# A change to a kernel

A Trainium2 kernel in raw Bass. Each change is traced through the code before it is run; then its result is given, and at the end why.

## The inputs

From the reference program:

~~~python
kernel_name = 'mk_adaln_attn_ffn_d1_seqx_r8_04c0f9'
~~~

The reference program's inputs, by name, type and shape:

~~~text
x: float32 [8, 128, 128]
itok_B_0_63: int32 [8]
condB_zX: float32 [8]
condB_zY: float32 [8]
condB_zR: float32 [8]
L0_cond_W: float32 [64, 128, 128]
L0_cond_b: float32 [64, 128]
L0_attn_Wq: float32 [128, 128]
L0_attn_bq: float32 [128]
L0_attn_Wk: float32 [128, 128]
L0_attn_bk: float32 [128]
L0_attn_Wv: float32 [128, 128]
L0_attn_bv: float32 [128]
L0_attn_Wo: float32 [128, 128]
L0_attn_bo: float32 [128]
L0_attn_Wq_lsr: float32 [16, 8, 32]
L0_attn_Wk_lsr: float32 [16, 8, 32]
L0_ffn_Wg: float32 [128, 8]
L0_ffn_W1: float32 [8, 128, 256]
L0_ffn_W2: float32 [8, 128, 256]
L0_ffn_W3: float32 [8, 256, 128]
~~~

## The kernel

This version passes the check below. Parts that the changes do not touch are left out, as marked.

~~~python
import concourse.bass as bass
from concourse import mybir
from contextlib import ExitStack
def adaln_attention_reaction_moe(
    nc: bass.Bass,
    x: bass.AP,
    category: bass.AP,
    coef_x: bass.AP,
    coef_y: bass.AP,
    coef_r: bass.AP,
    cond_w: bass.AP,
    cond_b: bass.AP,
    wq: bass.AP,
    bq: bass.AP,
    wk: bass.AP,
    bk: bass.AP,
    wv: bass.AP,
    bv: bass.AP,
    wo: bass.AP,
    bo: bass.AP,
    wq_lsr: bass.AP,
    wk_lsr: bass.AP,
# ... lines 23 to 27 left out
):
# ... lines 29 to 33 left out
    ALU = mybir.AluOpType
    ACT = mybir.ActivationFunctionType
    AX = mybir.AxisListType.X
    B, T, D = x.shape
    CATS = cond_w.shape[0]
    H, DH, RANK = wq_lsr.shape
    E, _, HID = w1.shape
    PAIRS = B // 2
    HALF = B // 2
    QR = 4
    QC = H // QR
    SLOTS = 2 * E
    GROUPS = 2 * QR
    PARTS = 3
    STACK = PARTS * PARTS * DH
    SCALE = float(RANK) ** -0.5
    MASKED = -1e30
    assert D == T == H * DH == 128 and HID == 256 and B == 8 and QC == 4
    ctx = ExitStack()
    with ctx:
        def sb(name, shape, dt=F32):
            return ctx.enter_context(nc.sbuf_tensor(name, shape, dt))
        def pb(name):
            return ctx.enter_context(nc.psum_tensor(name, [128, 512], F32))
        def sem(name):
            return ctx.enter_context(nc.semaphore(name))
        def stack_of(p, i):
            return stack[:, i, :, :] if p == 1 else stack_kept[:, p - 2, i, :, :]
        def group_at(f, s, ahead):
            n = (s + 9) // 2
            if s % 2 == 0 or (n >= GROUPS and not ahead):
                return None
            return (f + 1, n) if n < GROUPS else (f + 2, n - GROUPS)
        def tail_bank(p, s):
            if isinstance(p, int) and p == 0 and s < SLOTS - 1:
                return ps_y[s % 2][:, 0:2 * T]
            return ps_s[(s // 2 + s % 2 + 1) % 2][:, 0:2 * T]
        def uv_bank(f, s):
            ring = ps_uv + [ps_t, ps_m] if isinstance(f, int) and f == PAIRS - 1 else ps_uv
            return ring[s % len(ring)]
        def hidden_of(f, s):
            ring = [hidden[:, 0, :, :], hidden[:, 1, :, :]]
            if isinstance(f, int) and f == PAIRS - 1:
                ring += [y_nat[:, :, :], yT[:, :, :]]
            return ring[s % len(ring)]
        def silu_of(f, s):
            ring = [silu_u[:, 0, :], silu_u[:, 1, :]]
            if isinstance(f, int) and f == PAIRS - 1:
                ring.append(du_part[:, :, :].rearrange("h b t -> h (b t)"))
            return ring[s % len(ring)]
        def later(p):
            return not isinstance(p, int) or p > 0
        x_nat = sb("x_nat", [T, B, D])
        cond_w_sb = sb("cond_w_sb", [D, B, D])
        cond_b_sb = sb("cond_b_sb", [CATS, D])
        proj_w = sb("proj_w", [128, 3, D])
        wk_nat = sb("wk_nat", [128, D])
# ... lines 91 to 99 left out
        ident = sb("ident", [128, 128])
# ... lines 101 to 108 left out
        proj_wT = sb("proj_wT", [D, 3, 128])
        lsrT = sb("lsrT", [RANK, 2, 128])
        fold = sb("fold", [128, 128])
        wkT = sb("wkT", [D, 128])
        bk_fold = sb("bk_fold", [128, 1])
# ... lines 114 to 120 left out
        hT = sb("hT", [D, B, T])
# ... lines 122 to 130 left out
        coef_p = sb("coef_p", [T, 4, 2])
# ... lines 132 to 139 left out
        x1 = sb("x1", [T, 2, D + 2])
        side_sum = sb("side_sum", [T, 2, D])
        react = sb("react", [T, 2, D])
        react_x = sb("react_x", [T, 2, D])
# ... lines 144 to 163 left out
        q_trip = nc.dram_tensor("q_trip", [PAIRS, PARTS, DH, H, 2 * T], BF16).ap()
        k_trip = nc.dram_tensor("k_trip", [PAIRS, 2 * PARTS - 1, DH, H, 2 * T], BF16).ap()
        ps_uv = [pb("ps_uv0"), pb("ps_uv1")]
        ps_s = [pb("ps_s0"), pb("ps_s1")]
        ps_t = pb("ps_t")
        ps_y = [pb("ps_y0"), pb("ps_y1")]
        ps_m = pb("ps_m")
# ... lines 171 to 190 left out
        proj_tr = sem("proj_tr")
        proj_cp = sem("proj_cp")
# ... lines 193 to 203 left out
        cb_cp = sem("cb_cp")
# ... lines 205 to 209 left out
        xT_cp = sem("xT_cp")
# ... lines 211 to 213 left out
        q_cp = sem("q_cp")
        k_mm = sem("k_mm")
        k_cp = sem("k_cp")
# ... lines 217 to 243 left out
        coef_staged = sem("coef_staged")
        k_masked = sem("k_masked")
        react_done = sem("react_done")
        rx_done = sem("rx_done")
# ... lines 248 to 272 left out
        def _(sp):
            def gather_weights(half):
                for b in range(HALF * half, HALF * half + HALF):
                    cat = sp.value_load(cat_row[0:1, b:b + 1], min_val=0, max_val=CATS - 1)
                    sp.dma_start(cond_w_sb[:, b, :], cond_w[bass.ds(cat, 1), :, :].rearrange("a d h -> (a d) h"))\
                      .then_inc(in_cond_w[b], 16)
# ... lines 279 to 295 left out
            def stage_stack(f, b):
                sp.dma_start(stack[:, :, :, T * b:T * b + T],
                             stack_kept[:, bass.ds(f, 1), :, :, T * b:T * b + T]
                             .rearrange("k p i h t -> k (p i) h t")).then_inc(stack_in[b], 16)
            def store(f):
                sp.wait_ge(acc_done, E * f + E)
                sp.dma_start(out[bass.ds(2 * f, 2)].rearrange("b t d -> t b d"), result[:, :, :])\
                  .then_inc(out_done, 16)
            sp.dma_start(cat_row[:, :], category.rearrange("(a b) -> a b", a=1)).then_inc(in_cat, 16)
            sp.dma_start(x_nat[:, 0:HALF, :], x[0:HALF].rearrange("b t d -> t b d")).then_inc(in_x[0], 16)
            sp.wait_ge(in_cat, 16)
            gather_weights(0)
            sp.dma_start(x_nat[:, HALF:B, :], x[HALF:B].rearrange("b t d -> t b d")).then_inc(in_x[1], 16)
            gather_weights(1)
            for i, w in enumerate((w1, w2)):
# ... lines 311 to 327 left out
        def _(pool):
            pool.memset(ident[:, :], 0.0).then_inc(c_id, 1)
            pool.wait_ge(c_id, 1)
            pool.affine_select(out=ident[:, :], in_=ident[:, :], compare_op=ALU.not_equal, fill=1.0,
# ... lines 332 to 355 left out
            def second_difference():
                pool.memset(stencil[:, :], 0.0).then_inc(c_stencil, 1)
                for n, (first, size, base, value) in enumerate(
                        [(0, T, 0, -2.0), (0, T, 1, 1.0), (0, T, -1, 1.0), (0, 1, -1, 2.0), (T - 1, 1, 2 - T, 2.0)]):
                    pool.wait_ge(c_stencil, n + 1)
                    cells = stencil[:, first:first + size]
                    pool.affine_select(out=cells, in_=cells, compare_op=ALU.not_equal, fill=value,
                                       base=base, pattern=[[-1, size]], channel_multiplier=1).then_inc(c_stencil, 1)
            def rests(p):
                pool.wait_ge(part_cp[0], p)
                if p > 1:
                    pool.wait_ge(part_cp[2], p - 1)
                pool.tensor_tensor(qk_rest[:, :, :], qk_all[:, p, :, :], qk_parts[:, p, 0, :, :], ALU.subtract)\
                    .then_inc(rest_done, 1)
                pool.wait_ge(part_cp[1], p)
                pool.tensor_tensor(qk_parts[:, p, 2, :, :], qk_rest[:, :, :], qk_parts[:, p, 1, :, :],
                                   ALU.subtract).then_inc(part_cp[2], 1)
            def stage_values(p, b):
                pool.wait_ge(av_done, GROUPS * p - GROUPS + QR * (b + 1))
                pool.tensor_copy(
                    v_pad[:, QC * b:QC * b + QC, :].rearrange("j c (r x) -> j c r x", x=32 + DH)[:, :, :, 0:DH],
                    v_all[:, bass.ds(p, 1), b, :].rearrange("j p (c r d) -> j (p c) r d", c=QC, r=QR))\
                    .then_inc(v_staged, 1)
            def diffusion_terms(p):
                pool.wait_ge(x1_edges, p + 1)
                pool.tensor_tensor(side_sum[:, :, :], x1[:, :, 0:D], x1[:, :, 2:D + 2], ALU.add)\
                    .then_inc(side_done, 1)
                for b in range(2):
                    last = pool.tensor_scalar(react[:, b, :], x1[:, b, 1:D + 1], coef_p[:, 2, b:b + 1],
                                              coef_p[:, 3, b:b + 1], ALU.mult, ALU.add)
                last.then_inc(react_done, 1)
                pool.wait_ge(react_done, p + 1)
                pool.tensor_tensor(react_x[:, :, :], react[:, :, :], x1[:, :, 1:D + 1], ALU.mult)\
                    .then_inc(rx_done, 1)
            def place_gates(f):
                if later(f):
                    pool.wait_ge(acc_done, E * f)
                pool.wait_ge(gate2_done, 2 * f + 2)
                pool.wait_ge(compared, f + 1)
                pool.tensor_tensor(pick[:, :, :, :].rearrange("t b k e -> t (b k) e"), same[:, :, :],
                                   gate2[:, :, :].rearrange("t b (k a) -> t (b k) a", a=1).to_broadcast([T, 4, E]),
                                   ALU.mult).then_inc(picked, 1)
                pool.wait_ge(picked, f + 1)
                pool.tensor_tensor(gates[:, :, :], pick[:, :, 0, :], pick[:, :, 1, :], ALU.add)\
                    .then_inc(gates_done, 1)
            rests(1)
            second_difference()
            pool.wait_ge(in_rows, 16)
            for half in range(2):
                pool.wait_ge(in_x[half], 16)
                for b in range(HALF * half, HALF * half + HALF):
                    last = pool.tensor_tensor(xbo_all[:, b // 2, b % 2, :], x_nat[:, b, :], bo_rows[:, :], ALU.add)
                last.then_inc(xbo_done, 1)
            rests(2)
            rests(3)
            for q in range(QC):
                pool.wait_ge(hi_done, q + 1)
                pool.tensor_tensor(w12_lo[:, 1, 2 * q:2 * q + 2, :], w12_nat[:, 1, 2 * q:2 * q + 2, :],
                                   w12_hi[:, 1, 2 * q:2 * q + 2, :].bitcast(F32), ALU.subtract).then_inc(lo_done, 1)
            for b in range(2):
                stage_values(1, b)
            diffusion_terms(0)
            place_gates(0)
            def body(f, ahead):
                if ahead:
                    for b in range(2):
                        stage_values(f + 2, b)
                diffusion_terms(f + 1)
                place_gates(f + 1)
# ... lines 425 to 428 left out
        def _(act):
# ... lines 430 to 434 left out
            def exps(p, g):
                G = GROUPS * p + g
                act.wait_ge(max_done, G + 1)
                if g >= 2 or later(p):
                    act.wait_ge(pT_done, G - 1)
                if g % QR == 0 and later(p):
                    act.wait_ge(inv_done, 2 * p - 1 + g // QR)
                for c in range(QC):
                    last = nc.scalar.activation(probs[:, g % 2, c, :], ps_s[g % 2][:, T * c:T * c + T], ACT.Exp,
                                                bias=neg_max[:, g % 2, c:c + 1],
                                                accum_out=row_sum[:, g // QR, c, g % QR:g % QR + 1])
                last.then_inc(exp_done, 1)
            def copy_probsT(p, g):
                G = GROUPS * p + g
                act.wait_ge(pT_done, G + 1)
                if g >= 2 or later(p):
                    act.wait_ge(av_done, G - 1)
                nc.scalar.activation(probsT[:, g % 2, :, :], ps_t[:, :].rearrange("j (c i) -> j c i", c=QC), ACT.Copy)\
                    .then_inc(pT_cp, 1)
            def copy_yT(p):
                act.wait_ge(yT_mm, p + 1)
                nc.scalar.activation(yT[:, :, :], tail_bank(p, 10).rearrange("h (b i) -> h b i", b=2), ACT.Identity,
                                     bias=cols_in[:, 2:3]).then_inc(yT_cp, 1)
            def copy_duT(p):
                act.wait_ge(duT_mm, p + 1)
                nc.scalar.activation(duT[:, :, :], tail_bank(p, 14).rearrange("d (b s) -> d b s", b=2), ACT.Copy)\
                    .then_inc(duT_cp, 1)
            def tanh_slot(f, s):
                act.wait_ge(uv_done, SLOTS * f + s + 1)
                if s >= 2:
                    act.wait_ge(silu_done, SLOTS * f + s - 1)
                nc.scalar.activation(tanh_u[:, s % 2, :], uv_bank(f, s)[:, 0:2 * T], ACT.Tanh, scale=0.5)\
                    .then_inc(tanh_done, 1)
            def tanh_gap(f):
                act.wait_ge(gap_done, f + 1)
                nc.scalar.activation(gap_t[:, :], gap[:, :], ACT.Tanh, scale=0.5).then_inc(gap_tanh, 1)
            def copy_xT(half):
                act.wait_ge(xT_mm, half + 1)
                if half:
                    act.wait_ge(hT_mm, half)
                nc.scalar.activation(xT[:, :, :],
                                     ps_uv[0][:, :].rearrange("d (b t) -> d b t", b=HALF), ACT.Copy).then_inc(xT_cp, 1)
            def copy_q(half):
                act.wait_ge(q_mm, half + 1)
                nc.scalar.activation(qk_all[:, 2 * half:2 * half + 2, 0, :],
                                     ps_y[0][:, :].rearrange("h (p t) -> h p t", p=2), ACT.Identity,
                                     bias=cols_in[:, 1:2]).then_inc(q_cp, 1)
            def copy_v(half):
                act.wait_ge(v_mm, half + 1)
                nc.scalar.activation(v_all[:, 2 * half:2 * half + 2, :, :],
                                     ps_uv[0][:, :].rearrange("t (p b h) -> t p b h", p=2, b=2), ACT.Copy)\
                    .then_inc(v_cp, 1)
            def first_part(p):
                act.wait_ge(q_cp, p // 2 + 1)
                act.wait_ge(k_cp, p // 2 + 1)
                nc.scalar.activation(qk_parts[:, p, 0, :, :], qk_all[:, p, :, :], ACT.Copy).then_inc(part_cp[0], 1)
            def second_part(p):
                act.wait_ge(rest_done, p)
                nc.scalar.activation(qk_parts[:, p, 1, :, :], qk_rest[:, :, :], ACT.Copy).then_inc(part_cp[1], 1)
            def round_w12(q):
                if q == 0:
                    act.wait_ge(in_w12[0], 16)
                    act.wait_ge(in_w12[1], 16)
                nc.scalar.activation(w12_hi[:, :, 2 * q:2 * q + 2, :], w12_nat[:, :, 2 * q:2 * q + 2, :], ACT.Copy)\
                    .then_inc(hi_done, 1)
# ... lines 500 to 503 left out
            act.dma_start(proj_w[:, 2, :], wo).then_inc(in_wo, 16)
            act.wait_ge(in_cols, 48)
            copy_q(0)
            first_part(1)
            copy_v(0)
            second_part(1)
            fill = {1: [lambda: copy_xT(1)], 3: [lambda: copy_q(1)],
                    4: [lambda: copy_v(1), lambda: first_part(2), lambda: round_w12(0)],
                    5: [lambda: second_part(2), lambda: first_part(3), lambda: round_w12(1)],
                    6: [lambda: second_part(3), lambda: round_w12(2)], 7: [lambda: round_w12(3)]}
            for g in range(GROUPS):
                exps(0, g)
                for step in fill.get(g, []):
                    step()
            exps(1, 0)
            exps(1, 1)
            copy_probsT(1, 0)
            exps(1, 2)
            copy_probsT(1, 1)
            exps(1, 3)
            copy_probsT(1, 2)
            copy_probsT(1, 3)
            def body(f, ahead):
                for s in range(SLOTS):
                    if s == 11:
                        copy_yT(f + 1)
                    if s == 15:
                        copy_duT(f + 1)
                    tanh_slot(f, s)
                    if s == 1:
                        tanh_gap(f)
                    if group_at(f, s - 1, ahead):
                        exps(*group_at(f, s - 1, ahead))
                    if group_at(f, s - 2, ahead):
                        copy_probsT(*group_at(f, s - 2, ahead))
# ... lines 539 to 546 left out
        def _(dve):
            def row_max(p, g):
                dve.wait_ge(s_done, GROUPS * p + g + 1)
                nc.vector.tensor_reduce(neg_max[:, g % 2, :], ps_s[g % 2][:, :].rearrange("i (c j) -> i c j", c=QC),
                                        AX, ALU.max, negate=True).then_inc(max_done, 1)
            def copy_probsT(p, g):
                G = GROUPS * p + g
                dve.wait_ge(pT_done, G + 1)
                if g >= 2 or later(p):
                    dve.wait_ge(av_done, G - 1)
                nc.vector.tensor_copy(probsT[:, g % 2, :, :], ps_t[:, :].rearrange("j (c i) -> j c i", c=QC))\
                    .then_inc(pT_cp, 1)
            def stage_first_values():
                dve.wait_ge(c_zero, 1)
                dve.wait_ge(v_cp, 1)
                nc.vector.tensor_copy(
                    v_pad[:, :, :].rearrange("j n (r x) -> j n r x", r=QR)[:, :, :, 0:DH],
                    v_all[:, 0, :, :].rearrange("j b (c r d) -> j (b c) r d", c=QC, r=QR)).then_inc(v_staged, 2)
            def mask_keys(r):
                for c in range(QC):
                    h = QR * c + r
                    last = nc.vector.tensor_scalar(k_head[:, :, r, c, :],
                                                   qk_all[:, 0, 1, :].rearrange("k (b t) -> k b t", b=2),
                                                   head_rows[:, h:h + 1], None, ALU.mult)
                last.then_inc(k_masked, 1)
            def copy_yraw(p):
                dve.wait_ge(av_done, GROUPS * p + GROUPS)
                nc.vector.tensor_copy(yT_raw[:, :, :], ps_m[:, 0:2 * T].rearrange("h (b i) -> h b i", b=2))\
                    .then_inc(yraw_cp, 1)
            def invert_sums(p, b):
                dve.wait_ge(exp_done, GROUPS * p + QR * (b + 1))
                nc.vector.reciprocal(inv_sum[:, H * b:H * b + H], row_sum[:, b, :, :].rearrange("i c r -> i (c r)"))\
                    .then_inc(inv_done, 1)
            def norm_y(p):
                dve.wait_ge(ytr_done, p + 1)
                dve.wait_ge(inv_done, 2 * p + 2)
                nc.vector.tensor_tensor(
                    y_nat[:, :, :].rearrange("i b (h d) -> i (b h) d", h=H),
                    tail_bank(p, 9).rearrange("i (n d) -> i n d", d=DH),
                    inv_sum[:, :].rearrange("i (n a) -> i n a", a=1).to_broadcast([T, 2 * H, DH]),
                    ALU.mult).then_inc(ynorm_done, 1)
            def copy_yT(p):
                dve.wait_ge(yT_mm, p + 1)
                nc.vector.tensor_scalar(yT[:, :, :].rearrange("h b i -> h (b i)"), tail_bank(p, 10),
                                        cols_in[:, 2:3], None, ALU.add).then_inc(yT_cp, 1)
            def copy_duT(p):
                dve.wait_ge(duT_mm, p + 1)
                nc.vector.tensor_copy(duT[:, :, :], tail_bank(p, 14).rearrange("d (b s) -> d b s", b=2))\
                    .then_inc(duT_cp, 1)
            def first_residual(p):
                dve.wait_ge(o_done, p + 1)
                nc.vector.tensor_tensor(x1[:, :, 1:D + 1], tail_bank(p, 11).rearrange("t (b d) -> t b d", b=2),
                                        xbo_all[:, bass.ds(p, 1), :, :].rearrange("t p b d -> t (p b) d"),
                                        ALU.add).then_inc(x1_done, 1)
                if later(p):
                    dve.wait_ge(react_done, p)
                nc.vector.tensor_copy(coef_p[:, :, :], coef[:, bass.ds(p, 1), :, :]
                                      .rearrange("t p k b -> t (p k) b")).then_inc(coef_staged, 1)
                dve.wait_ge(x1_done, p + 1)
                nc.vector.tensor_copy(x1[:, :, 0:D + 2:D + 1], x1[:, :, 2:D:D - 3]).then_inc(x1_edges, 1)
            def diffuse(p):
                dve.wait_ge(side_done, p + 1)
                dve.wait_ge(rx_done, p + 1)
                for b in range(2):
                    nc.vector.scalar_tensor_tensor(du_part[:, b, :], side_sum[:, b, :], coef_p[:, 0, b:b + 1],
                                                   react_x[:, b, :], ALU.mult, ALU.add).then_inc(dup_done, 1)
                dve.wait_ge(lap_done, p + 1)
                for b in range(2):
                    dve.wait_ge(dup_done, 2 * p + b + 1)
                    last = nc.vector.scalar_tensor_tensor(du[:, b, :], tail_bank(p, 13)[:, D * b:D * b + D],
                                                          coef_p[:, 1, b:b + 1], du_part[:, b, :],
                                                          ALU.mult, ALU.add)
                last.then_inc(du_done, 1)
            def split_duT(p):
                if later(p):
                    dve.wait_ge(uv_done, SLOTS * p)
                dve.wait_ge(duT_cp, p + 1)
                flat = duT[:, :, :].rearrange("d b t -> d (b t)")
                nc.vector.tensor_copy(duT_hi[:, :], flat).then_inc(duh_cp, 1)
                dve.wait_ge(duh_cp, p + 1)
                nc.vector.tensor_tensor(duT_lo[:, :], flat, duT_hi[:, :].bitcast(F32), ALU.subtract)\
                    .then_inc(dul_cp, 1)
# ... lines 629 to 642 left out
            def weigh_experts(f):
                dve.wait_ge(index_f, f + 1)
                nc.vector.tensor_tensor(same[:, :, :], expert_f[:, :, :],
                                        top_f[:, :, :].rearrange("t b (k a) -> t (b k) a", a=1)
                                        .to_broadcast([T, 4, E]), ALU.is_equal).then_inc(compared, 1)
                dve.wait_ge(gap_tanh, f + 1)
                for k, sign in enumerate((0.25, -0.25)):
                    nc.vector.tensor_scalar(gate2[:, :, k:k + 1], gap_t[:, :].rearrange("t (b a) -> t b a", a=1),
                                            sign, 0.25, ALU.mult, ALU.add).then_inc(gate2_done, 1)
            def silu(f, s):
                dve.wait_ge(tanh_done, SLOTS * f + s + 1)
                if isinstance(f, int) and f == PAIRS - 1 and s >= 3:
                    dve.wait_ge(hid_done, SLOTS * f + s - 2)
                nc.vector.scalar_tensor_tensor(silu_of(f, s), tanh_u[:, s % 2, :], 1.0,
                                               uv_bank(f, s)[:, 0:2 * T], ALU.add, ALU.mult).then_inc(silu_done, 1)
            def gate_hidden(f, s):
                dve.wait_ge(silu_done, SLOTS * f + s + 1)
                if isinstance(f, int) and f == PAIRS - 1 and s >= 4:
                    dve.wait_ge(y_done, SLOTS * f + s - 3)
                nc.vector.tensor_tensor(hidden_of(f, s).rearrange("h b t -> h (b t)"), silu_of(f, s),
                                        uv_bank(f, s)[:, 2 * T:4 * T], ALU.mult).then_inc(hid_done, 1)
            def add_expert(f, e):
                dve.wait_ge(y_done, SLOTS * f + 2 * e + 2)
# ... lines 666 to 676 left out
                last.then_inc(acc_done, 1)
            def bias_h(half):
                dve.wait_ge(hT_mm, half + 1)
                part = slice(HALF * half, HALF * half + HALF)
                nc.vector.tensor_tensor(hT[:, part, :], ps_uv[1][:, :].rearrange("d (b t) -> d b t", b=HALF),
                                        cond_bias[:, part].rearrange("d (b a) -> d b a", a=1)
                                        .to_broadcast([D, HALF, T]), ALU.add).then_inc(hT_cp, 1)
            def bias_k(half):
                dve.wait_ge(k_mm, half + 1)
                nc.vector.tensor_scalar(qk_all[:, 2 * half:2 * half + 2, 1, :],
                                        ps_y[1][:, :].rearrange("h (p t) -> h p t", p=2), bk_fold[:, 0:1], None,
                                        ALU.add).then_inc(k_cp, 1)
            def w1_rest(q):
                dve.wait_ge(hi_done, q + 1)
                nc.vector.tensor_tensor(w12_lo[:, 0, 2 * q:2 * q + 2, :], w12_nat[:, 0, 2 * q:2 * q + 2, :],
                                        w12_hi[:, 0, 2 * q:2 * q + 2, :].bitcast(F32), ALU.subtract)\
                    .then_inc(lo_done, 1)
            nc.vector.memset(v_pad[:, :, :], 0.0).then_inc(c_zero, 1)
            nc.vector.memset(result[:, :, :], 0.0).then_inc(out_done, 1)
            dve.wait_ge(c_id, 2)
            nc.vector.tensor_copy(ident_b[:, :], ident[:, :]).then_inc(c_id, 1)
            dve.wait_ge(in_cond_b, 32)
            dve.wait_ge(c_iota, 2)
# ... lines 700 to 710 left out
            nc.vector.scalar_tensor_tensor(
                fold[:, :].rearrange("k (h d) -> k h d", h=H), ps_t[:, 0:128].rearrange("k (h d) -> k h d", h=H), SCALE,
                head_rows[:, :].rearrange("k (h a) -> k h a", a=1).to_broadcast([128, H, DH]), ALU.mult, ALU.mult)\
                .then_inc(fold_cp, 1)
            dve.wait_ge(cb_mm, 1)
            nc.vector.tensor_copy(cond_bias[:, :], ps_y[0][:, 0:B]).then_inc(cb_cp, 1)
            dve.wait_ge(wk_mm, 1)
            nc.vector.tensor_copy(wkT[:, :], ps_y[1][:, 0:128]).then_inc(wk_cp, 1)
            nc.vector.tensor_copy(bk_fold[:, :], ps_y[1][:, 128:129]).then_inc(wk_cp, 1)
            dve.wait_ge(cb_cp, 1)
            bias_h(0)
            dve.wait_ge(wk_cp, 2)
            bias_k(0)
            dve.wait_ge(k_cp, 1)
            mask_keys(0)
            mask_keys(1)
            dve.wait_ge(wo_tr, 1)
            nc.vector.tensor_copy(proj_wT[:, 2, :], ps_m[:, 0:128]).then_inc(wo_cp, 1)
            def prepare_coefficients():
                def rows(i):
                    return coef_rows[:, i, :].rearrange("t (p b) -> t p b", b=2)
                dve.wait_ge(in_coef, 48)
                nc.vector.tensor_copy(coef[:, :, 0, :], rows(0)).then_inc(coef_done, 1)
                nc.vector.tensor_copy(coef[:, :, 1, :], rows(1)).then_inc(coef_done, 1)
                nc.vector.tensor_scalar(coef[:, :, 2, :], rows(2), -1.0, None, ALU.mult).then_inc(coef_done, 1)
                nc.vector.scalar_tensor_tensor(coef[:, :, 3, :], rows(0), -2.0, rows(2), ALU.mult, ALU.add)\
                    .then_inc(coef_done, 1)
            fill = {0: lambda: mask_keys(2), 1: lambda: (mask_keys(3), stage_first_values()), 2: lambda: bias_h(1),
                    4: lambda: bias_k(1), 5: lambda: (prepare_coefficients(), w1_rest(0)),
                    6: lambda: w1_rest(1), 7: lambda: w1_rest(2)}
            for g in range(GROUPS):
                row_max(0, g)
                if g >= 2:
                    copy_probsT(0, g - 2)
                if g == QR:
                    invert_sums(0, 0)
                if g in fill:
                    fill[g]()
            row_max(1, 0)
            copy_probsT(0, GROUPS - 2)
            row_max(1, 1)
            copy_probsT(0, GROUPS - 1)
            invert_sums(0, 1)
            copy_yraw(0)
            w1_rest(3)
            norm_y(0)
            row_max(1, 2)
            copy_yT(0)
            dve.wait_ge(xbo_done, 2)
            dve.wait_ge(coef_done, 4)
            first_residual(0)
            row_max(1, 3)
            diffuse(0)
            copy_duT(0)
            split_duT(0)
            invert_sums(1, 0)
            row_max(1, 4)
            def body(f, ahead):
                for s in range(SLOTS):
                    if s >= 3 and s % 2 == 1:
                        add_expert(f, (s - 3) // 2)
                    if s >= 2 and s % 2 == 0 and group_at(f, s - 1, ahead):
                        row_max(*group_at(f, s - 1, ahead))
                    if s == 8:
                        invert_sums(f + 1, 1)
                    if s == 9:
                        copy_yraw(f + 1)
                    if s == 10:
                        norm_y(f + 1)
                    if s == 12:
                        first_residual(f + 1)
                    if s == 14:
                        diffuse(f + 1)
                    if s == SLOTS - 1:
                        split_duT(f + 1)
                    if s == 0:
                        rank_experts(f)
                    silu(f, s)
                    gate_hidden(f, s)
                    if s == 1:
                        weigh_experts(f)
                if ahead:
                    invert_sums(f + 2, 0)
                    row_max(f + 2, QR)
                add_expert(f, E - 1)
# ... lines 796 to 811 left out
        def _(pe):
            mm = nc.tensor.matmul
            def transpose_x(half):
                pe.wait_ge(in_x[half], 16)
                if half:
                    pe.wait_ge(v_cp, half)
                for b in range(HALF):
                    last = nc.tensor.transpose(ps_uv[0][:, T * b:T * b + T], x_nat[:, HALF * half + b, :], ident[:, :])
                last.then_inc(xT_mm, 1)
            def condition(half):
                pe.wait_ge(xT_cp, half + 1)
                if half:
                    pe.wait_ge(hT_cp, half)
                for b in range(HALF):
                    pe.wait_ge(in_cond_w[HALF * half + b], 16)
                    last = mm(ps_uv[1][:, T * b:T * b + T], cond_w_sb[:, HALF * half + b, :],
                              xT[:, b, :], start=True, stop=True)
                last.then_inc(hT_mm, 1)
            def project_q(half):
                pe.wait_ge(hT_cp, half + 1)
                if half:
                    pe.wait_ge(q_cp, half)
                mm(ps_y[0][:, :], proj_wT[:, 0, :], hT[:, HALF * half:HALF * half + HALF, :],
                   start=True, stop=True).then_inc(q_mm, 1)
            def project_k(half):
                if half:
                    pe.wait_ge(k_cp, half)
                mm(ps_y[1][:, :], wkT[:, :], hT[:, HALF * half:HALF * half + HALF, :],
                   start=True, stop=True).then_inc(k_mm, 1)
            def project_v(half):
                pe.wait_ge(xT_cp, half + 1)
                for b in range(HALF):
                    last = mm(ps_uv[0][:, D * b:D * b + D], hT[:, HALF * half + b, :], proj_wT[:, 1, :],
                              start=True, stop=True)
                last.then_inc(v_mm, 1)
            def scores(p, g):
                G = GROUPS * p + g
                b, r = g // QR, g % QR
                first_pair = isinstance(p, int) and p == 0
                if first_pair:
                    pe.wait_ge(q_cp, 1)
                    pe.wait_ge(k_masked, r + 1)
                elif isinstance(p, int) and p == 1:
                    if g == 0:
                        pe.wait_ge(q_in[1], 16)
                        pe.wait_ge(k_in[1], 16)
                elif r == 0:
                    pe.wait_ge(stack_in[b], 16 * (p - 1))
                if g >= 2 or later(p):
                    pe.wait_ge(exp_done, G - 1)
                if later(p) and g == 5:
                    pe.wait_ge(top_done, p)
                elif 2 <= g <= 4 and not (isinstance(p, int) and p < 2):
                    pe.wait_ge({2: yT_cp, 3: x1_done, 4: duT_cp}[g], p)
                mm(ps_s[g % 2][:, :], ident_b[:, :], causal_b[:, :, :], start=True, stop=False, skip_group_check=True)
                if first_pair:
                    last = mm(ps_s[g % 2][:, :], qk_all[:, 0, 0, T * b:T * b + T], k_head[:, b, r, :, :],
                              start=False, stop=True, skip_group_check=True)
                else:
                    for c in range(QC):
                        h = QR * c + r
                        last = mm(ps_s[g % 2][:, T * c:T * c + T], stack[:, 0, h, T * b:T * b + T],
                                  stack[:, 1, h, T * b:T * b + T],
                                  start=False, stop=True, skip_group_check=True)
                last.then_inc(s_done, 1)
            def transpose_probs(p, g):
                G = GROUPS * p + g
                pe.wait_ge(exp_done, G + 1)
                if g >= 1 or later(p):
                    pe.wait_ge(pT_cp, G)
                for c in range(QC):
                    last = nc.tensor.transpose(ps_t[:, T * c:T * c + T], probs[:, g % 2, c, :], ident[:, :])
                last.then_inc(pT_done, 1)
            def weigh_values(p, g):
                b, r = g // QR, g % QR
                pe.wait_ge(pT_cp, GROUPS * p + g + 1)
                if r == 0:
                    pe.wait_ge(v_staged, 2 * p + b + 1)
                if g == 0 and later(p):
                    pe.wait_ge(yraw_cp, p)
                for c in range(QC):
                    last = mm(ps_m[32 * c:32 * c + 32, T * b:T * b + T], v_pad[:, QC * b + c, 32 * r:32 * r + 32],
                              probsT[:, g % 2, c, :], start=r == 0, stop=r == QR - 1)
                last.then_inc(av_done, 1)
            def transpose_y(p):
                pe.wait_ge(yraw_cp, p + 1)
                for b in range(2):
                    last = nc.tensor.transpose(tail_bank(p, 9)[:, D * b:D * b + D], yT_raw[:, b, :], ident[:, :])
                last.then_inc(ytr_done, 1)
            def transpose_y_back(p):
                pe.wait_ge(ynorm_done, p + 1)
                for b in range(2):
                    last = nc.tensor.transpose(tail_bank(p, 10)[:, T * b:T * b + T], y_nat[:, b, :], ident[:, :])
                last.then_inc(yT_mm, 1)
            def project_out(p):
                pe.wait_ge(yT_cp, p + 1)
                for b in range(2):
                    last = mm(tail_bank(p, 11)[:, D * b:D * b + D], yT[:, b, :], proj_wT[:, 2, :], start=True, stop=True)
                last.then_inc(o_done, 1)
            def laplace_tokens(p):
                pe.wait_ge(x1_done, p + 1)
                mm(tail_bank(p, 13), stencil[:, :], x1[:, :, 1:D + 1], start=True, stop=True).then_inc(lap_done, 1)
            def transpose_du(p):
                pe.wait_ge(du_done, p + 1)
                for b in range(2):
                    last = nc.tensor.transpose(tail_bank(p, 14)[:, T * b:T * b + T], du[:, b, :], ident[:, :])
                last.then_inc(duT_mm, 1)
            def score_experts(p):
                pe.wait_ge(duT_cp, p + 1)
                for b in range(2):
                    last = mm(tail_bank(p, 15)[:, E * b:E * b + E], duT[:, b, :], w_gate_sb[:, :], start=True, stop=True)
                last.then_inc(lg_mm, 1)
# ... lines 924 to 938 left out
            def expert_down(f, s):
                e, c = s // 2, s % 2
                pe.wait_ge(hid_done, SLOTS * f + s + 1)
                if c == 0 and e >= 2:
                    pe.wait_ge(acc_done, E * f + e - 1)
                for b in range(2):
                    last = mm(ps_y[e % 2][:, D * b:D * b + D], hidden_of(f, s)[:, b, :], w3_sb[:, e, c, :],
                              start=c == 0 and b == 0, stop=c == 1, skip_group_check=True)
                last.then_inc(y_done, 1)
            pe.wait_ge(c_id, 2)
            pe.wait_ge(in_lsr, 32)
            for i in range(2):
                last = nc.tensor.transpose(ps_s[1][0:RANK, 128 * i:128 * i + 128], lsr_nat[:, i, :], ident[:, :])
            last.then_inc(lsr_tr, 1)
            transpose_x(0)
            pe.wait_ge(lsr_cp, 1)
            mm(ps_t[:, 0:128], lsrT[:, 1, :], lsrT[:, 0, :], start=True, stop=True).then_inc(fold_mm, 1)
            pe.wait_ge(in_proj, 32)
            for i in range(2):
                last = nc.tensor.transpose(ps_s[0][:, 128 * i:128 * i + 128], proj_w[:, i, :], ident[:, :])
            last.then_inc(proj_tr, 1)
            pe.wait_ge(onehot_done, 1)
            mm(ps_y[0][:, 0:B], cond_b_sb[:, :], onehot[:, :], start=True, stop=True).then_inc(cb_mm, 1)
            pe.wait_ge(fold_cp, 1)
            pe.wait_ge(in_wk, 16)
            pe.wait_ge(in_cols, 48)
            mm(ps_y[1][:, 0:128], wk_nat[:, :], fold[:, :], start=True, stop=True)
            mm(ps_y[1][:, 128:129], fold[:, :], cols_in[:, 0:1], start=True, stop=True).then_inc(wk_mm, 1)
            condition(0)
            pe.wait_ge(wk_cp, 2)
            pe.wait_ge(hT_cp, 1)
            project_k(0)
            pe.wait_ge(proj_cp, 1)
            pe.wait_ge(cb_cp, 1)
            project_q(0)
            project_v(0)
            pe.wait_ge(in_wo, 16)
            nc.tensor.transpose(ps_m[:, 0:128], proj_w[:, 2, :], ident[:, :]).then_inc(wo_tr, 1)
            pe.wait_ge(c_id, 3)
            pe.wait_ge(c_causal, 2)
            for g in range(GROUPS + 1):
                scores(g // GROUPS, g % GROUPS)
                if g == 1:
                    transpose_x(1)
                if g == 2:
                    condition(1)
                if g == 3:
                    project_q(1)
                    project_k(1)
                if g == 4:
                    project_v(1)
                if g >= 2:
                    transpose_probs(0, g - 2)
                if g == 3:
                    pe.wait_ge(wo_cp, 1)
                if g >= 3:
                    weigh_values(0, g - 3)
# ... lines 996 to 998 left out
            weigh_values(0, GROUPS - 1)
            transpose_probs(1, 0)
            transpose_y(0)
            scores(1, 2)
            transpose_y_back(0)
            transpose_probs(1, 1)
            weigh_values(1, 0)
            project_out(0)
            scores(1, 3)
            weigh_values(1, 1)
            pe.wait_ge(c_stencil, 6)
            laplace_tokens(0)
            transpose_probs(1, 2)
            weigh_values(1, 2)
            transpose_du(0)
            scores(1, 4)
# ... lines 1015 to 1019 left out
            def body(f, ahead):
                for s in range(SLOTS):
                    expert_up(f, s)
                    if group_at(f, s, ahead):
                        scores(*group_at(f, s, ahead))
                    if s >= 1:
                        expert_down(f, s - 1)
                    if group_at(f, s - 2, ahead):
                        transpose_probs(*group_at(f, s - 2, ahead))
                    if group_at(f, s - 3, ahead):
                        weigh_values(*group_at(f, s - 3, ahead))
                    if s == 9:
                        transpose_y(f + 1)
                    if s == 10:
                        transpose_y_back(f + 1)
                    if s == 11:
                        project_out(f + 1)
                    if s == 13:
                        laplace_tokens(f + 1)
                    if s == 14:
                        transpose_du(f + 1)
                    if s == SLOTS - 1:
                        score_experts(f + 1)
                expert_down(f, SLOTS - 1)
# ... lines 1044 to 1051 left out
_INS = ["x", "itok_B_0_63", "condB_zX", "condB_zY", "condB_zR", "L0_cond_W", "L0_cond_b", "L0_attn_Wq", "L0_attn_bq",
        "L0_attn_Wk", "L0_attn_bk", "L0_attn_Wv", "L0_attn_bv", "L0_attn_Wo", "L0_attn_bo", "L0_attn_Wq_lsr",
        "L0_attn_Wk_lsr", "L0_ffn_Wg", "L0_ffn_W1", "L0_ffn_W2", "L0_ffn_W3"]
_OUT = ((8, 128, 128), "float32")
def kernel(**inputs):
# ... lines 1057 to 1062 left out
    for name in _INS:
        a = _np.ascontiguousarray(inputs[name])
        arrays[f"in_{name}_dram"] = a
        args.append(nc.dram_tensor(f"in_{name}_dram", a.shape, _mybir.dt.from_np(a.dtype), kind="ExternalInput").ap())
    shape, dtype = _OUT
    args.append(nc.dram_tensor("out_dram", shape, _mybir.dt.from_np(_np.dtype(dtype)), kind="ExternalOutput").ap())
# ... lines 1069 to 1072 left out
~~~

## The check

Each version is built for the chip and then run in the instruction-level simulator with its race detector on. The run must end, and the outputs must be finite and agree with the reference within bounds. A version can fail by a data race, a semaphore race, a deadlock, NaN or inf, wrong values, a read of memory that it has not written, or a refusal by the build. The simulator fills memory that was never written with NaN and refuses most reads of bytes that still belong to an earlier tile. The race detector takes semaphore waits and drains, with what follows from them, as order. Queue order serves between TensorE's matmuls and transposes, except in the row-tile case below; on another engine it does not order a compute instruction's write after an earlier compute instruction's read, whatever the distance. It also counts as data races, when nothing orders them, two engines on one PSUM bank and 32-partition quadrant, reads included; two matmuls from different row tiles of one tiling mode into one bank and quadrant; and two Pool instructions in which different Q7 cores both read or both write the same 16 partitions, the cores being counted from each operand's start partition. A wait on an engine's compute instruction covers its earlier compute instructions. Most reads of SBUF or PSUM bytes last written under another tensor's name are refused, padding included.

## Change 1, to the kernel above

~~~diff
--- before.py
+++ after.py
@@ -81,6 +81,10 @@
             if isinstance(f, int) and f == PAIRS - 1:
                 ring.append(du_part[:, :, :].rearrange("h b t -> h (b t)"))
             return ring[s % len(ring)]
+        def q_bank(half):
+            return ps_uv[0] if half else ps_y[0]
+        def k_bank(half):
+            return ps_uv[1] if half else ps_y[1]
         def later(p):
             return not isinstance(p, int) or p > 0
         x_nat = sb("x_nat", [T, B, D])
@@ -380,6 +384,8 @@
                 pool.wait_ge(x1_edges, p + 1)
                 pool.tensor_tensor(side_sum[:, :, :], x1[:, :, 0:D], x1[:, :, 2:D + 2], ALU.add)\
                     .then_inc(side_done, 1)
+                if not later(p):
+                    return
                 for b in range(2):
                     last = pool.tensor_scalar(react[:, b, :], x1[:, b, 1:D + 1], coef_p[:, 2, b:b + 1],
                                               coef_p[:, 3, b:b + 1], ALU.mult, ALU.add)
@@ -477,7 +483,7 @@
             def copy_q(half):
                 act.wait_ge(q_mm, half + 1)
                 nc.scalar.activation(qk_all[:, 2 * half:2 * half + 2, 0, :],
-                                     ps_y[0][:, :].rearrange("h (p t) -> h p t", p=2), ACT.Identity,
+                                     q_bank(half)[:, :].rearrange("h (p t) -> h p t", p=2), ACT.Identity,
                                      bias=cols_in[:, 1:2]).then_inc(q_cp, 1)
             def copy_v(half):
                 act.wait_ge(v_mm, half + 1)
@@ -507,10 +513,8 @@
             first_part(1)
             copy_v(0)
             second_part(1)
-            fill = {1: [lambda: copy_xT(1)], 3: [lambda: copy_q(1)],
-                    4: [lambda: copy_v(1), lambda: first_part(2), lambda: round_w12(0)],
-                    5: [lambda: second_part(2), lambda: first_part(3), lambda: round_w12(1)],
-                    6: [lambda: second_part(3), lambda: round_w12(2)], 7: [lambda: round_w12(3)]}
+            fill = {0: [lambda: round_w12(0)], 1: [lambda: round_w12(1)], 2: [lambda: round_w12(2)],
+                    3: [lambda: round_w12(3)], 5: [lambda: copy_xT(1)], 7: [lambda: copy_q(1)]}
             for g in range(GROUPS):
                 exps(0, g)
                 for step in fill.get(g, []):
@@ -520,8 +524,13 @@
             copy_probsT(1, 0)
             exps(1, 2)
             copy_probsT(1, 1)
+            first_part(2)
             exps(1, 3)
+            copy_v(1)
+            second_part(2)
             copy_probsT(1, 2)
+            first_part(3)
+            second_part(3)
             copy_probsT(1, 3)
             def body(f, ahead):
                 for s in range(SLOTS):
@@ -604,6 +613,15 @@
                                       .rearrange("t p k b -> t (p k) b")).then_inc(coef_staged, 1)
                 dve.wait_ge(x1_done, p + 1)
                 nc.vector.tensor_copy(x1[:, :, 0:D + 2:D + 1], x1[:, :, 2:D:D - 3]).then_inc(x1_edges, 1)
+            def react_first_pair():
+                dve.wait_ge(coef_staged, 1)
+                for b in range(2):
+                    last = nc.vector.tensor_scalar(react[:, b, :], x1[:, b, 1:D + 1], coef_p[:, 2, b:b + 1],
+                                                   coef_p[:, 3, b:b + 1], ALU.mult, ALU.add)
+                last.then_inc(react_done, 1)
+                dve.wait_ge(react_done, 1)
+                nc.vector.tensor_tensor(react_x[:, :, :], react[:, :, :], x1[:, :, 1:D + 1], ALU.mult)\
+                    .then_inc(rx_done, 1)
             def diffuse(p):
                 dve.wait_ge(side_done, p + 1)
                 dve.wait_ge(rx_done, p + 1)
@@ -684,7 +702,7 @@
             def bias_k(half):
                 dve.wait_ge(k_mm, half + 1)
                 nc.vector.tensor_scalar(qk_all[:, 2 * half:2 * half + 2, 1, :],
-                                        ps_y[1][:, :].rearrange("h (p t) -> h p t", p=2), bk_fold[:, 0:1], None,
+                                        k_bank(half)[:, :].rearrange("h (p t) -> h p t", p=2), bk_fold[:, 0:1], None,
                                         ALU.add).then_inc(k_cp, 1)
             def w1_rest(q):
                 dve.wait_ge(hi_done, q + 1)
@@ -714,11 +732,11 @@
                 .then_inc(fold_cp, 1)
             dve.wait_ge(cb_mm, 1)
             nc.vector.tensor_copy(cond_bias[:, :], ps_y[0][:, 0:B]).then_inc(cb_cp, 1)
+            dve.wait_ge(cb_cp, 1)
+            bias_h(0)
             dve.wait_ge(wk_mm, 1)
             nc.vector.tensor_copy(wkT[:, :], ps_y[1][:, 0:128]).then_inc(wk_cp, 1)
             nc.vector.tensor_copy(bk_fold[:, :], ps_y[1][:, 128:129]).then_inc(wk_cp, 1)
-            dve.wait_ge(cb_cp, 1)
-            bias_h(0)
             dve.wait_ge(wk_cp, 2)
             bias_k(0)
             dve.wait_ge(k_cp, 1)
@@ -735,9 +753,9 @@
                 nc.vector.tensor_scalar(coef[:, :, 2, :], rows(2), -1.0, None, ALU.mult).then_inc(coef_done, 1)
                 nc.vector.scalar_tensor_tensor(coef[:, :, 3, :], rows(0), -2.0, rows(2), ALU.mult, ALU.add)\
                     .then_inc(coef_done, 1)
-            fill = {0: lambda: mask_keys(2), 1: lambda: (mask_keys(3), stage_first_values()), 2: lambda: bias_h(1),
-                    4: lambda: bias_k(1), 5: lambda: (prepare_coefficients(), w1_rest(0)),
-                    6: lambda: w1_rest(1), 7: lambda: w1_rest(2)}
+            fill = {0: lambda: mask_keys(2), 1: lambda: (mask_keys(3), stage_first_values()), 2: lambda: w1_rest(0),
+                    3: lambda: w1_rest(1), 4: lambda: w1_rest(2), 5: lambda: w1_rest(3), 6: lambda: bias_h(1),
+                    7: lambda: prepare_coefficients()}
             for g in range(GROUPS):
                 row_max(0, g)
                 if g >= 2:
@@ -752,13 +770,14 @@
             copy_probsT(0, GROUPS - 1)
             invert_sums(0, 1)
             copy_yraw(0)
-            w1_rest(3)
             norm_y(0)
             row_max(1, 2)
             copy_yT(0)
+            bias_k(1)
             dve.wait_ge(xbo_done, 2)
             dve.wait_ge(coef_done, 4)
             first_residual(0)
+            react_first_pair()
             row_max(1, 3)
             diffuse(0)
             copy_duT(0)
@@ -830,16 +849,14 @@
             def project_q(half):
                 pe.wait_ge(hT_cp, half + 1)
                 if half:
-                    pe.wait_ge(q_cp, half)
-                mm(ps_y[0][:, :], proj_wT[:, 0, :], hT[:, HALF * half:HALF * half + HALF, :],
+                    pe.wait_ge(xT_cp, half + 1)
+                mm(q_bank(half)[:, :], proj_wT[:, 0, :], hT[:, HALF * half:HALF * half + HALF, :],
                    start=True, stop=True).then_inc(q_mm, 1)
             def project_k(half):
-                if half:
-                    pe.wait_ge(k_cp, half)
-                mm(ps_y[1][:, :], wkT[:, :], hT[:, HALF * half:HALF * half + HALF, :],
+                mm(k_bank(half)[:, :], wkT[:, :], hT[:, HALF * half:HALF * half + HALF, :],
                    start=True, stop=True).then_inc(k_mm, 1)
             def project_v(half):
-                pe.wait_ge(xT_cp, half + 1)
+                pe.wait_ge(q_cp if half else xT_cp, half + 1)
                 for b in range(HALF):
                     last = mm(ps_uv[0][:, D * b:D * b + D], hT[:, HALF * half + b, :], proj_wT[:, 1, :],
                               start=True, stop=True)
@@ -945,7 +962,11 @@
                     last = mm(ps_y[e % 2][:, D * b:D * b + D], hidden_of(f, s)[:, b, :], w3_sb[:, e, c, :],
                               start=c == 0 and b == 0, stop=c == 1, skip_group_check=True)
                 last.then_inc(y_done, 1)
+            def keep_busy(n):
+                for _ in range(n):
+                    nc.tensor.transpose(ps_s[0][:, 384:512], ident[:, :], ident[:, :])
             pe.wait_ge(c_id, 2)
+            keep_busy(18)
             pe.wait_ge(in_lsr, 32)
             for i in range(2):
                 last = nc.tensor.transpose(ps_s[1][0:RANK, 128 * i:128 * i + 128], lsr_nat[:, i, :], ident[:, :])
@@ -959,12 +980,14 @@
             last.then_inc(proj_tr, 1)
             pe.wait_ge(onehot_done, 1)
             mm(ps_y[0][:, 0:B], cond_b_sb[:, :], onehot[:, :], start=True, stop=True).then_inc(cb_mm, 1)
+            keep_busy(8)
+            condition(0)
             pe.wait_ge(fold_cp, 1)
             pe.wait_ge(in_wk, 16)
             pe.wait_ge(in_cols, 48)
             mm(ps_y[1][:, 0:128], wk_nat[:, :], fold[:, :], start=True, stop=True)
             mm(ps_y[1][:, 128:129], fold[:, :], cols_in[:, 0:1], start=True, stop=True).then_inc(wk_mm, 1)
-            condition(0)
+            keep_busy(6)
             pe.wait_ge(wk_cp, 2)
             pe.wait_ge(hT_cp, 1)
             project_k(0)
@@ -978,15 +1001,12 @@
             pe.wait_ge(c_causal, 2)
             for g in range(GROUPS + 1):
                 scores(g // GROUPS, g % GROUPS)
-                if g == 1:
+                if g == 5:
                     transpose_x(1)
-                if g == 2:
+                if g == 6:
                     condition(1)
-                if g == 3:
+                if g == 7:
                     project_q(1)
-                    project_k(1)
-                if g == 4:
-                    project_v(1)
                 if g >= 2:
                     transpose_probs(0, g - 2)
                 if g == 3:
@@ -1002,9 +1022,11 @@
             scores(1, 2)
             transpose_y_back(0)
             transpose_probs(1, 1)
+            project_k(1)
             weigh_values(1, 0)
             project_out(0)
             scores(1, 3)
+            project_v(1)
             weigh_values(1, 1)
             pe.wait_ge(c_stencil, 6)
             laplace_tokens(0)
~~~

### Trace

1. The diff in order.
   - `q_bank`/`k_bank`: half 1 of q moves to `ps_uv[0]`, and half 1 of k to `ps_uv[1]`.
   - Pool `diffusion_terms` returns after `side_sum` when p is 0.
   - `copy_q` reads `q_bank`.
   - ACT `fill`: `round_w12` at g 0 to 3, `copy_xT(1)` at 5, `copy_q(1)` at 7. `first_part(2)`, `copy_v(1)`, `second_part(2)`, `first_part(3)`, `second_part(3)` move among the pair 1 steps.
   - DVE gains `react_first_pair` (react, react_x, `react_done`, `rx_done`), and `bias_k` reads `k_bank`.
   - DVE `bias_h(0)` moves before the `wkT` copies.
   - DVE `fill` is reordered. `w1_rest(3)` moves into it, and `bias_k(1)` now follows `copy_yT(0)`.
   - PE waits change in `project_q/k/v`.
   - `keep_busy` transposes `ident` into `ps_s[0][:, 384:512]` 18, 8 and 6 times.
   - `condition(0)` moves before the wk matmuls.
   - PE half 1 work moves to g 5, 6 and 7. `project_k(1)` goes after `transpose_probs(1, 1)`, and `project_v(1)` after `scores(1, 3)`.

2. Banks for half 1. `transpose_x(1)` fills `ps_uv[0]`, and `copy_xT(1)` raises `xT_cp` to 2. `project_q(1)` waits `xT_cp >= 2` before overwriting that bank, and `hT_cp >= 2`, so hT columns 4 to 7 exist. `copy_q(1)` raises `q_cp` to 2, and `project_v(1)` waits `q_cp >= 2`. `project_k(1)` writes `ps_uv[1]`, last read by `bias_h(1)`, whose `hT_cp` 2 PE has already seen. These four orders hold.

3. `react_first_pair`. Does it read `coef_p` and x1 after they are written? It waits `coef_staged >= 1`, and `first_residual` waits `x1_done` before the edges copy. react is read after `react_done >= 1`. `first_residual(1)` waits `react_done >= 1` before rewriting `coef_p`, now raised by DVE itself. Pool's `react_done >= p + 1` for p = 1 needs 2: one from DVE and one from Pool. Pool reaches that only after `x1_edges >= 2`, which follows the DVE increments. Totals agree.

4. Loop g = 5 to 7, hunting a cycle.
   - g 5: PE `scores(0,5)` needs `exp_done >= 4`. `transpose_x(1)` needs `v_cp >= 1`, and then `transpose_probs(0,3)` gives `pT_done` 4. ACT `exps(0,5)` needs `max_done` 6 and `pT_done` 4, then `copy_xT(1)` runs.
   - g 6: `condition(1)` needs `xT_cp` 2, which ACT supplies. `transpose_probs(0,4)` gives `pT_done` 5 for DVE, whose `bias_h(1)` then raises `hT_cp` to 2.
   - g 7: `scores(0,7)` needs `exp_done >= 6`, given by `exps(0,5)`. `project_q(1)` and `transpose_probs(0,5)` follow, and `exps(0,7)` needs `pT_done` 6.

   No cycle in the loop.

5. `keep_busy`. The first 18 transposes read `ident` after `c_id >= 2`. The 8 after `cb_mm` write bank `ps_s[0]` while the `proj_tr` transposes left in `ps_s[0][:, 0:256]` still have to be copied under `proj_cp`. PE waits `proj_cp >= 1` only later, before `project_q(0)`. Between them PE waits only `onehot_done >= 1`. By the PSUM page of the Trainium skill, disjoint columns of one bank and quadrant still collide. The copy's engine and place, and the onehot instruction, are in omitted lines, so an order through `onehot_done` cannot be excluded. This stays a likely but unproved B.

6. The moved parts chain. Pool order is unchanged: `rests(1)`, `second_difference`, xbo, `rests(2)`, `rests(3)`, four w12 subtracts, `stage_values(1, 0)`, `stage_values(1, 1)`, `diffusion_terms(0)`. `rests(2)` waits `part_cp[0] >= 2`, then `part_cp[1] >= 2`. `rests(3)` waits `part_cp[0] >= 3` and `part_cp[1] >= 3`. Who supplies these now, and behind what? ACT order is `copy_probsT(1, 1)`, `first_part(2)`, `exps(1, 3)`, `copy_v(1)`, `second_part(2)`, `copy_probsT(1, 2)`, `first_part(3)`, `second_part(3)`.

7. `first_part(2)` needs `q_cp` 2 and `k_cp` 2. `bias_k(1)` follows `copy_yT(0)`, which needs `yT_mm` 1 from `transpose_y_back(0)`. PE issues that and then `project_k(1)` before it meets anything of pair 1's values. So `part_cp[0]` reaches 2, Pool writes `qk_rest`, `rest_done` is 2, and Pool sleeps on `part_cp[1] >= 2`.

8. `second_part(2)` stands behind `exps(1, 3)`, where G = 11: `act.wait_ge(max_done, 12)`. `row_max(1, 3)` on DVE waits `s_done >= 12`, which comes from `scores(1, 3)`. On PE the order is `project_k(1)`, `weigh_values(1, 0)`, `project_out(0)`, `scores(1, 3)`.

9. `weigh_values(1, 0)`: r = 0, b = 0, so `pe.wait_ge(v_staged, 3)`. `stage_first_values` adds 2. The third comes from Pool's `stage_values(1, 0)`, which is behind `rests(2)` and `rests(3)`. So PE waits for Pool at `v_staged` 3, Pool waits for ACT at `part_cp[1]` 2, ACT waits for DVE at `max_done` 12, and DVE waits for PE at `s_done` 12.

10. Does anything break the ring? `v_staged` is raised in the printed code only by those two functions. DVE reaches `row_max(1, 3)` only after `first_residual(0)`, which itself waits `o_done >= 1` from `project_out(0)`, also behind the blocked `weigh_values(1, 0)`. That makes the ring tighter. Before the change, the ACT `fill` ran `first_part(2)` at g 4, `second_part(2)` and `first_part(3)` at 5, and `second_part(3)` at 6. Pool could then stage pair 1's values long before. The ring depends on no timing.

11. Remaining places. `bias_h(0)` moved earlier needs `hT_mm` 1 from `condition(0)`, now ahead of the wk matmuls, with `cb_cp` waited. `fold_cp` precedes it on DVE, so no cycle. `w1_rest(q)` at g = q + 2 needs `hi_done` q + 1, given at ACT g = q. The DVE operands of `react_first_pair` are all SBUF tensors, with `[T, 1]` scalars in its `tensor_scalar`, which VectorE accepts.

12. Weighing. The four-engine wait ring in the printed lines is certain on every schedule. The `ps_s[0]` bank overlap at start-up would be met earlier, but it rests on omitted lines. The forecast is a hang in the pair 1 prologue, with PE held at `v_staged >= 3`; a data race on `ps_s[0]` is the alternative.

Verdict before the run: it deadlocks (chance of passing: 3 in 100).

### Result

The version failed with a data race.

~~~text
PsumBankConflict: PSUM bank conflict (core 0): DVE READ(ps_s0) and the earlier PE WRITE(ps_s0) both use PSUM bank 2, partitions 0-31, and nothing orders them: the earlier instruction is PE instruction #36 and engine DVE is only synchronized with PE instructions through #27.
Prior Instruction I-1624 :  PE Matmult out=[dt.float32@ps_s0_set+384:[[512, 128], [1, 128]]] in=[dt.float32@ident_set:[[128, 128], [1, 128]], dt.float32@ident_set:[[128, 128], [1, 128]]] start_tensor_calc=True stop_tensor_calc=True is_transpose=True tile_size=(128, 128) tile_position=(0, 0) 
Current Instruction I-901 : DVE TensorCopy wait:S[proj_tr]>=1 out=[dt.float32@proj_wT_set:[[384, 128], [1, 256]]] in=[dt.float32@ps_s0_set:[[512, 128], [1, 256]]]  update:S[proj_cp]++1
~~~

## Trying a fix

Step 5 found this: PE #36 is the last of `keep_busy(8)`, in `ps_s[0]`, while the DVE copy's `proj_tr` wait covers only #27. `ps_m`, unread before `wo_tr`, separates all fillers. The ring of steps 6 to 10 is mended too, by moving the parts before `exps(1, 3)`.

~~~diff
--- before.py
+++ after.py
@@ -526,10 +526,10 @@
             copy_probsT(1, 1)
             first_part(2)
+            second_part(2)
+            first_part(3)
+            second_part(3)
             exps(1, 3)
             copy_v(1)
-            second_part(2)
             copy_probsT(1, 2)
-            first_part(3)
-            second_part(3)
             copy_probsT(1, 3)
             def body(f, ahead):
@@ -965,5 +965,5 @@
             def keep_busy(n):
                 for _ in range(n):
-                    nc.tensor.transpose(ps_s[0][:, 384:512], ident[:, :], ident[:, :])
+                    nc.tensor.transpose(ps_m[:, 384:512], ident[:, :], ident[:, :])
             pe.wait_ge(c_id, 2)
             keep_busy(18)
~~~

In the printed code no engine reads `ps_m` until after `wo_tr`, so the fillers meet only later PE writes there. The parts for pairs 2 and 3 need `q_cp` 2, `k_cp` 2 and Pool's `rest_done`, all reachable before `weigh_values(1, 0)`; Pool can then raise `v_staged` to 3. `copy_v(1)` still precedes both `probsT` copies. The omitted DMA and expert waits remain the main risk, since the parts finish later than in the original kernel. Chance of passing: 82 in 100.

The patched version passed the check.

The run confirms that the two hunks together pass; it was not repeated on a chip. Neither was tested alone, so the ring was never observed. Moving the dummies to `ps_m` adds no wait. The other hunk makes ACT wait for `rest_done` 2 and 3 before `exps(1, 3)`, giving up part of the change's interleaving. A `proj_cp` wait before `keep_busy(8)` was another place to mend the race, at the cost of added order.

## Why change 1 failed

Disjoint columns do not help: the stated check and the Trainium skill's PSUM page both go by bank and 32-partition quadrant. Before the change, the printed PE code wrote nothing to `ps_s[0]` between the projection transposes and its wait on `proj_cp`.

A chip would be at risk too. That page measures a TensorE write against a VectorE read in one bank and quadrant as `PSUM_COLLISION`, status 1004, with mostly wrong data read. It strikes when the accesses overlap in time.

The trace in hindsight. The verdict named the wrong failure. Step 5 had the right pair, bank and rule, but left the race "a likely but unproved B", and step 12 put the ring first although the bank conflict comes far earlier in the run. The escape was an order through `onehot_done`. `pe.wait_ge(proj_cp, 1)` stands after all three `keep_busy` calls, so only an onehot producer ordered after the copy could have put the copy before the `keep_busy(8)` writes, and the message shows that nothing ordered the pair. Step 5 also never counted the PE instructions.

The ring of steps 6 to 10 recounts correctly: `v_staged` 3, `part_cp[1]` 2, `max_done` 12, `s_done` 12. It was not seen in a run, since the race stopped the failing version first and the patched version breaks it at ACT.

To carry over. When dummy TensorE work is added to keep the array busy, list every access that another engine makes to its PSUM bank in the same 32-partition quadrants, whatever the columns, and find for each the wait that orders it before or after the dummy writes. Rank a start-up conflict ahead of a later hang.
